# A change to a kernel

A Trainium2 kernel in raw Bass. Each change is traced through the code before it is run; then its result is given, and at the end why.

## The inputs

From the reference program:

~~~python
kernel_name = 'mk_decoder_postln_d1_seqx_r2_d645f7'
~~~

The reference program's inputs, by name, type and shape:

~~~text
x: float32 [32, 100, 512]
ctx_1024: float32 [32, 722, 512]
L0_attn_Wq: float32 [512, 512]
L0_attn_Wk: float32 [512, 512]
L0_attn_Wv: float32 [512, 512]
L0_attn_Wo: float32 [512, 512]
L0_attn_bo: float32 [512]
L0_attn_w: float32 [16]
L0_attn_v: float32 [16]
L0_xattn_Wq: float32 [512, 512]
L0_xattn_bq: float32 [512]
L0_xattn_Wk: float32 [512, 512]
L0_xattn_bk: float32 [512]
L0_xattn_Wv: float32 [512, 512]
L0_xattn_bv: float32 [512]
L0_xattn_Wo: float32 [512, 512]
L0_xattn_bo: float32 [512]
L0_ffn_w_gate: int32 [1536, 512]
L0_ffn_w_up: int32 [1536, 512]
L0_ffn_w_down: int32 [512, 1536]
~~~

## The kernel

This version passes the check below. Parts that the changes do not touch are left out, as marked.

~~~python
from contextlib import ExitStack
import math
import concourse.bass as bass
from concourse import mybir
B, T, S, D, H = 32, 100, 722, 512, 16
HD = D // H
F = 1536
P = 128
KD = D // P
KF = F // P
N = B * T
GT = 640
NG = N // GT
TT = GT // P
HALF = GT // 2
# ... lines 16 to 35 left out
def wait_apart(eng, sem, value, passed):
    wait(eng, sem, value)
    eng.sem_inc(passed, 1)
# ... lines 39 to 50 left out
class Split:
    def __init__(self, sb, name, shape):
        self.parts = [sb(name + "_high", shape, F32R), sb(name + "_low", shape, F32R)]
    def __getitem__(self, part):
        return self.parts[part]
def split_weights(raws, targets, staging, sem_loaded, sem_high, sem_low, present=0):
# ... lines 57 to 59 left out
    def load(sp, which=every):
        for n in which:
            wait(sp, sem_high, KD * (n - 1))
            wait(sp, sem_low, KD * (n - 1))
            sp.dma_start(staging[n % 2], raws[n]).then_inc(sem_loaded[n % 2], 16)
    def high(act, which=every, chunks=range(KD)):
        for n in which:
            for k in chunks:
                wait(act, sem_loaded[n % 2], loaded(n))
                act.activation(targets[n][0][:, k, :], staging[n % 2][:, k, :], ACT.Copy).then_inc(sem_high, 1)
    def low(dve, which=every, chunks=range(KD)):
        for n in which:
            for k in chunks:
                wait(dve, sem_high, KD * n + k + 1)
                wait(dve, sem_loaded[n % 2], loaded(n))
                dve.tensor_tensor(targets[n][1][:, k, :], staging[n % 2][:, k, :],
# ... lines 76 to 82 stand in the diff
    TOTAL = NG * UNITS
    BEFORE = 11
    V_RING = 3
    V_UNIT = (8, 9, 18, 19, 20)
    HH = H // 2
# ... lines 88 to 92 left out
    with ExitStack() as ctx, ExitStack() as of_attention, ExitStack() as of_units, ExitStack() as of_outputs:
        def sb(name, shape, dt=F32):
            return of_attention.enter_context(nc.sbuf_tensor("A_" + name, shape, dt))
        def right(held, name, shape, dt=F32):
            return held.enter_context(nc.sbuf_tensor(name, shape, dt, side="right"))
        def unit_sb(name, shape, dt=F32):
            return right(of_units, "A_" + name, shape, dt)
        def out_sb(name, shape, dt=F32):
            return right(of_outputs, "C_" + name, shape, dt)
        def psum(name):
            return ctx.enter_context(nc.psum_tensor("A_" + name, [P, 512], F32))
        staging = [right(ctx, f"wstage{i}", [P, KD, D]) for i in range(2)]
        ident = cross_w("ident", [P, P], F32)
        minus_half = cross_w("minus_half", [P, 1], F32)
        largest = cross_w("biggest1", [P, 1], F32), cross_w("biggest_all", [P, 1], F32), cross_w("inexact", [P, 1], I32)
        W = [Split(unit_sb, n, [P, KD, D]) for n in ("wq", "wk", "wv")]
# ... lines 109 to 119 left out
        vs = [sb(f"v{i}", [T, D]) for i in range(3)]
# ... lines 121 to 124 left out
        neg_max = sb("neg_max", [T, 2, H])
        rowsum, inv = sb("rowsum", [T, 2, HH]), sb("inv", [T, 2, HH])
# ... lines 127 to 131 left out
        first_loaded = [sem("A_first_loaded0"), sem("A_first_loaded1")]
# ... lines 133 to 137 left out
        next_loaded, consts = sem("A_next_loaded"), sem("A_consts")
# ... lines 139 to 157 left out
        def slot(s, i):
            first, last = units_before(s), units_before(s + 1)
# ... lines 160 to 168 left out
        bo_b, bq_c = out_sb("bo_b", [P, D]), out_sb("bq_c", [P, KD])
        oraw, os = out_sb("oraw", [P, KD, GT]), Split(out_sb, "o", [P, KD, GT])
        xb = out_sb("xb", [P, TT, D])
        r = [out_sb(f"r{i}", [P, D]) for i in range(2)]
        stats = [out_sb(f"stats{i}", [P, 6]) for i in range(2)]
        mv = [out_sb(f"mv{i}", [P, 2]) for i in range(2)]
        var_eps = [out_sb(f"var_eps{i}", [P, 1]) for i in range(2)]
        rstd = [out_sb(f"rstd{i}", [P, 1]) for i in range(2)]
        x1 = out_sb("x1", [P, TT, D])
        x1s = Split(out_sb, "x1s", [P, KD, GT])
        qo = out_sb("qo", [P, KD, GT])
        ints = [out_sb(f"ints{j}", [P, F], I32) for j in range(3)]
        piece_max = out_sb("piece_max", [P, 3])
# ... lines 182 to 187 stand in the diff
        w_loaded_c = [sem("C_w_loaded0"), sem("C_w_loaded1")]
        w_high_c, w_low_c = sem("C_w_high"), sem("C_w_low")
        o_loaded = sem("C_o_loaded")
        o_high, o_low = sem("C_o_high"), sem("C_o_low")
        xb_loaded, xb_done = sem("C_x_loaded"), sem("C_xb_done")
        y_done, r_done, stat_done, mv_done, eps_done = (sem("C_" + n) for n in
                                                        ("y_done", "r_done", "stat_done", "mv_done", "eps_done"))
        rstd_done, x1_done, x1_stored = sem("C_rstd_done"), sem("C_x1_done"), sem("C_x1_stored")
        tx_done, th_done, tl_done = sem("C_t_done"), sem("C_th_done"), sem("C_tl_done")
        q_done, qf_done = sem("C_q_done"), sem("C_qf_done")
        q_stored = sem("C_q_stored")
        int_loaded, int_max = [sem(f"C_int_loaded{j}") for j in range(3)], sem("C_int_max")
        biggest_done = sem("C_biggest_done")
        assert KD <= NG - 1
        with nc.Block() as block:
            c_load, c_high, c_low = split_weights([r.rearrange("(k p) n -> p k n", p=P) for r in raws], norm_w + cross,
                                                  [t[:, :, :] for t in staging], w_loaded_c, w_high_c, w_low_c, present=2)
            @block.sync
            def _(sp):
                x_cols = xT.rearrange("(k p) t -> p k t", p=P)
                tiled = [d.rearrange("(m p) t -> p m t", p=P) for d in (q_d, k_d, o_d)]
                def load_x(g):
# ... lines 210 to 212 left out
                    sp.dma_start(xraw[:, :, :], x_cols[:, :, col(g * GT, GT)]).then_inc(x_loaded, 16)
# ... lines 214 to 302 left out
                for s in range(B + 3):
# ... lines 304 to 317 left out
                    if s == LAST_UNITS + 1:
                        sp.wait_ge(unit_done, TOTAL)
                        for which in range(2):
                            for h in range(2):
                                sp.wait_ge(qk_stored[which][h], 16 * NG)
                        for i in range(V_RING):
                            sp.wait_ge(v_stored[i], 16 * ((TT * NG - i + V_RING - 1) // V_RING))
                        sp.sem_inc(a_freed, 1)
# ... lines 326 to 345 left out
                sp.sem_inc(b_freed, 1)
# ... lines 347 to 349 left out
                for g in range(NG - 1):
                    if g + 2 < NG:
                        load_x1(g + 2)
                    store(g + 1)
                    if g + 3 < NG:
                        load_o(g + 3)
# ... lines 356 to 364 stand in the diff
                pool.memset(ident[:, :], 0.0).then_inc(consts, 1)
                pool.wait_ge(consts, 2)
                pool.affine_select(out=ident[:, :], in_=ident[:, :], compare_op=ALU.not_equal, fill=1.0,
                                   base=0, pattern=[[-1, P]], channel_multiplier=1).then_inc(consts, 1)
                def split_x(g, k):
# ... lines 370 to 374 left out
                    pool.tensor_tensor(xs[g % 2][1][:, k, :], xraw[:, k, :], xs[g % 2][0][:, k, :].bitcast(F32),
                                       ALU.subtract).then_inc(x_low, 1)
# ... lines 377 to 390 left out
                def add_bias(g, i):
                    if i == 0:
                        pool.wait_ge(xb_loaded, 16 * (g + TT))
                    pool.tensor_tensor(xb[:, i, :], xb[:, i, :], bo_b[:, :], ALU.add).then_inc(xb_done, 1)
                pool.memset(minus_half[:, :], -0.5).then_inc(consts, 1)
                second = slice(HALF, GT)
                pool.wait_ge(first_loaded[1], 16)
# ... lines 398 to 400 left out
                pool.tensor_tensor(xs[0][1][:, :, second], xraw[:, :, second], xs[0][0][:, :, second].bitcast(F32),
                                   ALU.subtract).then_inc(x_low, 1)
# ... lines 403 to 414 left out
                for s in range(1, B + 2):
# ... lines 416 to 420 left out
                    for g in range(2, NG):
# ... lines 422 to 425 left out
                for g in range(NG):
                    add_bias(g, 0)
                    add_bias(g, 1)
                    for i in range(TT):
                        n = TT * g + i
                        pool.wait_ge(eps_done, n + 1)
                        wait(pool, x1_done, n - 1)
                        pool.tensor_tensor(rstd[n % 2][:, :], var_eps[n % 2][:, :], minus_half[:, :], ALU.pow)\
# ... lines 434 to 439 stand in the diff
                    if n == 0:
                        act.wait_ge(wq_loaded[k], 16)
                        tile = slice(k * P, (k + 1) * P)
                        act.activation(W[0][0][:, :, tile], staging[0][:, :, tile], ACT.Copy).then_inc(w_high, 1)
                        return
                    raw = (staging[1], wv_raw)[n - 1]
                    act.wait_ge(w_loaded[n], 16)
                    act.activation(W[n][0][:, k, :], raw[:, k, :], ACT.Copy).then_inc(w_high, 1)
# ... lines 448 to 454 left out
                def take_unit(u):
                    g, r = divmod(u, UNITS)
                    act.wait_ge(unit_done, u + 1)
                    if r in V_UNIT:
                        n = TT * g + V_UNIT.index(r)
                        wait(act, v_stored[n % V_RING], 16 * (n // V_RING))
                        act.activation(v_out[n % V_RING][:, :], ps_u[u % 3][:, 0:D], ACT.Copy).then_inc(unit_out, 1)
# ... lines 462 to 465 left out
                    act.activation(qk_out[which][h][:, m, :], ps_u[u % 3][:, 0:HALF], ACT.Copy).then_inc(unit_out, 1)
                def exps(b, half):
                    act.wait_ge(max_done, 2 * b + half + 1)
                    wait(act, inv_done, 2 * (b - 1) + half + 1)
                    for i in range(HH):
                        h = HH * half + i
                        head = e[b % 2][0:T, h, 0:T]
                        act.activation(head, head, ACT.Exp, bias=neg_max[:, b % 2, h:h + 1],
                                       accum_out=rowsum[:, half, i:i + 1]).then_inc(exp_done, 1)
                def take_result(b):
                    act.wait_ge(pv_done, b + 1)
                    wait(act, o_stored[b % 2], 16 * (b // 2))
                    act.activation(oo[b % 2][:, :, :], ps_o[:, :].rearrange("p (m t) -> p m t", m=QUADS)[:, :, 0:T],
                                   ACT.Copy).then_inc(o_done, 1)
# ... lines 480 to 491 left out
                for k in range(KD):
                    act.activation(xs[0][0][:, k, 0:HALF], xraw[:, k, 0:HALF], ACT.Copy).then_inc(first_high, 1)
# ... lines 494 to 503 left out
                for s in range(B + 3):
# ... lines 505 to 521 left out
                    if s == B + 1:
                        c_high(act, [1])
                for i in range(TT):
                    high_o(1, i)
                for g in range(NG):
                    for i in range(TT):
                        high_x1(g, i)
                    if g + 2 < NG:
                        for i in range(TT):
                            high_o(g + 2, i)
                    if g == 0:
# ... lines 533 to 538 stand in the diff
                    for k in range(KD):
                        dve.wait_ge(w_high, KD * n + k + 1)
                        if n == 0:
                            dve.wait_ge(wq_loaded[k], 16)
                            tile = slice(k * P, (k + 1) * P)
                            dve.tensor_tensor(W[0][1][:, :, tile], staging[0][:, :, tile],
                                              W[0][0][:, :, tile].bitcast(F32), ALU.subtract).then_inc(w_low, 1)
                            continue
                        raw = (staging[1], wv_raw)[n - 1]
                        dve.wait_ge(w_loaded[n], 16)
                        dve.tensor_tensor(W[n][1][:, k, :], raw[:, k, :], W[n][0][:, k, :].bitcast(F32),
                                          ALU.subtract).then_inc(w_low, 1)
                def table_arguments(m):
                    if m == 0:
                        dve.wait_ge(rows_loaded, 32)
                        dve.wait_ge(consts, 1)
# ... lines 555 to 709 left out
            def _(pe):
# ... lines 711 to 767 left out
                def project_q(g):
                    pe.wait_ge(tl_done, TT * (g + 1))
                    for u in range(QU):
                        n, m, h = QU * g + u, u // 2, u % 2
                        wait(pe, qf_done, n - 3)
                        products(pe, ps_q[u % 4][:, 0:HALF], SPLIT, KD,
                                 lambda a, k: norm_w[1][a][:, k, m * P:(m + 1) * P],
                                 lambda b, k: x1s[b][:, k, h * HALF:(h + 1) * HALF]).then_inc(q_done, 1)
                def between(s, i):
                    if s == B + 1 and i > 1:
                        if i == 2:
                            pe.wait_ge(w_low_c, KD)
# ... lines 780 to 786 left out
                pe.wait_ge(consts, 3)
# ... lines 788 to 803 left out
                for g in range(NG):
                    for i in range(TT):
                        transpose_x1(g, i)
                        if g + 1 < NG:
                            project_o(g + 1, i)
# ... lines 809 to 815 stand in the diff
    PARTS = 3
    PART = -(-S // PARTS)
    BANK_HALF = 256
    HALVES = ((0, 362), (362, S))
# ... lines 820 to 823 left out
    RUN = ST * 32
# ... lines 825 to 832 left out
    SLOTS = 4
    RESULT_AT = {1: QUADS * B - 2, 5: QUADS * B - 1}
    TURNED_FREE = {5: QUADS * B - 2, 16: QUADS * B - 1}
# ... lines 836 to 842 stand in the diff
        class Region:
            def __init__(self, start, end):
                self.at, self.end = start, end
            def __call__(self, name, shape, dt=F32):
                held = nc.alloc_sbuf_tensor_at(name, shape, dt, offset=self.at)
                self.at += -(-4 * math.prod(shape[1:]) // 32) * 32
                assert self.at <= self.end
                return held
        rest_size = 104576
        rest_at = (nc.sbuf_usable_end - rest_size) // 32 * 32
# ... lines 853 to 859 stand in the diff
        qraw = rest("D_qraw", [P, QUADS, T])
        qs = rest("D_queries", [P, QUADS, BLOCKS, 32])
        vs = [rest("D_values0", [P, ST, D]), None]
        e = [rest(f"D_e{i}", [P, 2, ST * P]) for i in range(2)]
        turned = [rest(f"D_turned{i}", [P, BLOCKS, 4, RUN]) for i in range(2)]
        vs[1] = rest("D_values1", [P, ST, D])
        pT = [rest(f"D_pT{i}", [P, BLOCKS, 4, RUN]) for i in range(2)]
        oo = [rest(f"D_o{i}", [P, QUADS, T]) for i in range(2)]
        bk_c, bv_c = rest("D_bk_c", [P, KD]), rest("D_bv_c", [P, KD])
        neg_max, rowsum, inv = (rest("D_" + n, [P, 4]) for n in ("neg_max", "rowsum", "inv"))
        middle = Region(middle_at, rest_at)
        acts = Split(middle, "E_acts", [P, KD, GT])
        acts_raw = Region(middle.at - 4 * KD * GT, middle.at)("E_acts_raw", [P, KD, GT])
        wos = Split(middle, "E_wo", [P, KD, D])
        wo_raw = Region(middle.at - 4 * KD * D, middle.at)("E_wo_raw", [P, KD, D])
        bo_b = middle("E_bo_b", [P, D])
        x1b = [middle(f"E_x1b{i}", [P, D]) for i in range(2)]
        first_x1 = [*x1b, None, None, middle("E_x1_last", [P, D])]
        r = {"a": middle("E_r_a", [P, D])}
        y = [middle(f"E_y{i}", [P, D]) for i in range(2)]
        first_x1[2:4] = y
        stats = {n: middle("E_stats_" + n, [P, 6]) for n in "ab"}
        mv = {n: middle("E_mv_" + n, [P, 2]) for n in "ab"}
        var_eps = {n: middle("E_var_eps_" + n, [P, 1]) for n in "ab"}
        rstd = {n: middle("E_rstd_" + n, [P, 1]) for n in "ab"}
        EARLY = 5
        PIECES = 3 * KD
        first = Region(low, middle_at)
        oraw = first("E_oraw", [P, KD, GT])
        x2 = first("E_x2", [P, TT, D])
        r["b"] = first("E_r_b", [P, D])
        gated = [first(f"E_gated{i}", [P, HALF]) for i in range(2)]
        early_at = first.at
        hidden = Region(rest_at, nc.sbuf_usable_end)
        hs = Split(hidden, "E_hidden", [P, KF, GT])
        late_at = hidden.at
        def weights(name, dt):
            early, late = Region(early_at, middle_at), Region(late_at, nc.sbuf_usable_end)
            return [(early if n < EARLY else late)(f"E_{name}{n}", [P, F], dt) for n in range(PIECES)]
        w_int, w_f32, w_f32r = weights("w_int", I32), weights("w_f32", F32), weights("w_f32r", F32R)
        with ExitStack() as of_attention:
            ps_s = of_attention.enter_context(nc.psum_tensor("D_ps_s", [P, 4 * PARTS * BANK_HALF], F32))
        of_head = ps_s[:, :].rearrange("p (h a c) -> p h a c", h=4, a=PARTS)
        def psum(name):
            return ctx.enter_context(nc.psum_tensor(name, [P, 512], F32))
        ps_t = [psum(f"E_ps_t{i}") for i in range(2)]
        ps_g, ps_u = [psum(f"E_ps_g{i}") for i in range(2)], [psum(f"E_ps_u{i}") for i in range(2)]
        with ExitStack() as of_attention:
            ps_p = [of_attention.enter_context(nc.psum_tensor(f"D_ps_p{i}", [P, 512], F32)) for i in range(2)]
# ... lines 909 to 915 stand in the diff
        s_done, max_done, exp_done = sem("D_s_done"), sem("D_max_done"), sem("D_exp_done")
        left_bank = sem("D_left_bank")
        inv_done, turn_done = sem("D_inv_done"), sem("D_turn_done")
# ... lines 919 to 924 left out
        def moved_count(quad):
            return 16 * BLOCKS * BLOCKS * (quad // QUADS + 1)
        def moved_sem(quad):
            return moved[quad % QUADS]
# ... lines 929 to 943 left out
        turn, unit_count, before = {}, {}, []
# ... lines 945 to 975 left out
        y_done, t_done, th_done, tl_done = (sem("E_" + n) for n in ("y_done", "t_done", "th_done", "tl_done"))
        gu_done, silu_done, h_done, hh_done, hl_done = (sem("E_" + n) for n in
                                                        ("gu_done", "silu_done", "h_done", "hh_done", "hl_done"))
        d_done = sem("E_d_done")
        sum_done = {n: sem("E_sum_" + n) for n in "ab"}
        stat_done = {n: sem("E_stat_" + n) for n in "ab"}
        mv_done = {n: sem("E_mv_" + n) for n in "ab"}
        eps_done = {n: sem("E_eps_" + n) for n in "ab"}
        rstd_done = {n: sem("E_rstd_" + n) for n in "ab"}
        normed = {n: sem("E_norm_" + n) for n in "ab"}
# ... lines 986 to 989 left out
        def groups(eng, body):
            body(0)
            with eng.Fori(1, NG - 1) as g:
# ... lines 993 to 995 left out
        def piece(n):
            if n < 2 * KD:
                return (w_gate, w_up)[n % 2].rearrange("(k p) n -> p k n", p=P)[:, :, n // 2 * FC:(n // 2 + 1) * FC]
            k = (n - 2 * KD) * (KF // KD)
            return w_down[k * P:(k + KF // KD) * P, :].rearrange("(a p) n -> p a n", p=P)
        def split_before(g):
            return KD + TT * (g - 1) if isinstance(g, int) else g * TT + (KD - TT)
        def x1_rows(g, i):
            return (x1b[i % 2] if later(g) else first_x1[i])[:, :]
# ... lines 1005 to 1013 stand in the diff
                o_rows = o_d.rearrange("(m p) t -> p m t", p=P)
                q_rows = cq_d.rearrange("(m p) t -> p m t", p=P)
                def load_ctx(b, k):
                    wait(sp, c_low, KD * b + k - 1)
                    sp.dma_start(craw[k % 2][:, :], c_rows[b, :, k, :]).then_inc(c_loaded[k % 2], 16)
# ... lines 1019 to 1024 left out
                def move(quad):
                    sp.wait_ge(turn_done, 4 * quad + 4)
                    wait(sp, pv_done, quad - 1)
                    for d in range(1, BLOCKS):
                        for a in (0, 2, 1, 3):
                            j = (a + d) % BLOCKS
                            sp.dma_start(pT[quad % 2][32 * j:32 * (j + 1), a, :, :],
                                         turned[quad % 2][32 * a:32 * (a + 1), j, :, :]).then_inc(moved_sem(quad), 16)
                eo_rows = o_d.rearrange("(k p) t -> p k t", p=P)
                def load_o(g):
                    if later(g):
                        sp.wait_ge(o_low, split_before(g))
                    sp.dma_start(oraw[:, :, :], eo_rows[:, :, col(g * GT, GT)]).then_inc(o_loaded, 16)
# ... lines 1038 to 1051 left out
                def load_first_outputs():
                    sp.wait_ge(u_done, max(unit_count[i] for i in unit_count if i[1] == B - 2))
                    sp.wait_ge(c_low, KD * B)
                    sp.dma_start(wo_raw[:, :, :], wo.rearrange("(k p) n -> p k n", p=P)).then_inc(wo_loaded, 16)
                    for par in range(2):
                        sp.wait_ge(stored[par], 16 * (GT * 2 // T // 2 + 1))
                    sp.dma_start(acts_raw[:, :, :], eo_rows[:, :, 0:GT]).then_inc(o_loaded, 16)
# ... lines 1059 to 1071 stand in the diff
                        move(QUADS * b - 1)
                    if b + 2 < B:
                        load_ctx(b + 2, 0)
                        load_ctx(b + 2, 1)
# ... lines 1076 to 1081 left out
                    if b + 2 < B:
                        load_ctx(b + 2, 2)
# ... lines 1084 to 1087 left out
                sp.dma_start(bo_b[:, :], bo.rearrange("(a n) -> a n", a=1).broadcast_to([P, D])).then_inc(bo_loaded, 16)
                for i in range(TT):
                    sp.dma_start(first_x1[i][:, :], x1_d[col(i * P, P), :]).then_inc(x1_loaded[i % 2], 16)
# ... lines 1091 to 1122 left out
            def _(pool):
# ... lines 1124 to 1133 left out
                def split_piece(b, k):
# ... lines 1135 to 1137 left out
                    pool.tensor_copy(cs[b % 2][0][:, k, :], craw[k % 2][:, :]).then_inc(c_high, 1)
                    pool.wait_ge(c_high, KD * b + k + 1)
                    pool.tensor_tensor(cs[b % 2][1][:, k, :], craw[k % 2][:, :],
                                       cs[b % 2][0][:, k, :].bitcast(F32), ALU.subtract).then_inc(c_low, 1)
                last = QUADS * B - 1
                def add_bias(g, i):
# ... lines 1144 to 1148 left out
                    pool.tensor_tensor(rows, rows, bo_b[:, :], ALU.add).then_inc(x1b_done, 1)
# ... lines 1150 to 1154 left out
                def low_h(g):
                    for u in range(HU):
# ... lines 1157 to 1163 left out
                        cols = slice(h * HALF, (h + 1) * HALF)
                        pool.tensor_tensor(hs[1][:, c, cols], gated[u % 2][:, :], hs[0][:, c, cols].bitcast(F32),
                                           ALU.subtract).then_inc(hl_done, 1)
                def low_of(target, source, sem_high, k, sem_low):
                    pool.wait_ge(sem_high, k + 1)
                    pool.tensor_tensor(target[1][:, k, :], source[:, k, :], target[0][:, k, :].bitcast(F32),
                                       ALU.subtract).then_inc(sem_low, 1)
                def body(g):
                    low_h(g)
                    for i in range(TT):
# ... lines 1174 to 1185 stand in the diff
                for s in range(-PAIRS, MAIN):
                    if s >= 0:
                        normalise_first(s)
# ... lines 1189 to 1192 left out
                    if s >= MAIN - 2:
                        for k in range(2):
                            low_of(acts, acts_raw, o_high, 2 * (s - MAIN + 2) + k, o_low)
# ... lines 1196 to 1214 left out
            def _(act):
                def take_keys(b, u):
# ... lines 1217 to 1219 left out
                    act.activation(ks[:, m, first:end], bank("k", b, u)[:, 0:end - first], ACT.Identity,
                                   bias=bk_c[:, m:m + 1]).then_inc(k_done, 1)
                def take_values(b, i):
# ... lines 1223 to 1226 left out
                    act.activation(vs[b % 2][0:rows, i, :], bank("v", b, i)[0:rows, 0:D], ACT.Copy).then_inc(v_done, 1)
                def exps(n):
                    act.wait_ge(max_done, 2 * (n // 2) + 2)
                    wait(act, turn_done, 2 * (n // 2) - 2)
                    act.activation(e[n // 2 % 2][:, n % 2, 0:PARTS * PART].rearrange("p (a c) -> p a c", a=PARTS),
                                   parts_of(n), ACT.Exp, bias=neg_max[:, n % 4:n % 4 + 1],
                                   accum_out=rowsum[:, n % 4:n % 4 + 1]).then_inc(exp_done, 1)
                def normalise_second(s):
                    act.wait_ge(inv_done, 2 * s + 2)
                    head = e[s % 2][:, 1, 0:S]
                    act.activation(head, head, ACT.Copy, scale=inv[:, 2 * (s % 2) + 1:2 * (s % 2) + 2])\
                       .then_inc(norm_done[1], 1)
                def move_diagonal(s):
                    quad = s // 2 - 1
                    act.wait_ge(turn_done, 4 * quad + 4)
                    wait(act, pv_done, quad - 1)
                    for a in ((0, 2), (1, 3))[s % 2]:
# ... lines 1244 to 1252 stand in the diff
                    if s >= STEPS:
                        move_diagonal(s)
                        return
# ... lines 1256 to 1268 left out
                def high_o(g):
# ... lines 1270 to 1272 left out
                    for i in range(TT):
                        cols = slice(i * P, (i + 1) * P)
                        act.activation(acts[0][:, :, cols], oraw[:, :, cols], ACT.Copy).then_inc(o_high, 1)
# ... lines 1276 to 1345 left out
            def _(dve):
# ... lines 1347 to 1351 left out
                def inverse(n):
                    dve.wait_ge(exp_done, n + 1)
                    wait(dve, norm_done[n % 2], n // 2 - 1)
                    dve.reciprocal(inv[:, n % 4:n % 4 + 1], rowsum[:, n % 4:n % 4 + 1]).then_inc(inv_done, 1)
                def turn_blocks(s, h):
                    quad = s // 2
                    dve.wait_ge(norm_done[h], s + 1)
                    if quad > 1:
                        dve.wait_ge(moved_sem(quad - 2), moved_count(quad - 2))
                    dve.transpose(turned[quad % 2][:, :, 2 * (s % 2) + h, :].rearrange("p j (t r) -> p t j r", r=32),
                                  e[s % 2][:, h, :].rearrange("p (t j r) -> p t j r", j=BLOCKS, r=32))\
                       .then_inc(turn_done, 1)
                def take_result(quad):
                    b, m = quad // QUADS, quad % QUADS
                    dve.wait_ge(pv_done, quad + 1)
                    if m == 0:
                        wait(dve, stored[b % 2], 16 * (b // 2))
                    dve.tensor_scalar(oo[b % 2][:, m, :], bank("o", quad, 0)[:, 0:T], bv_c[:, m:m + 1], None, ALU.add)\
# ... lines 1370 to 1380 stand in the diff
                dve.tensor_scalar(inexact[:, :], biggest_all[:, :], EXACT, None, ALU.is_gt).then_inc(flagged, 1)
                def maxima(s):
                    maximum(2 * s)
# ... lines 1384 to 1396 left out
                def add_and_stats(name, n, add):
# ... lines 1398 to 1400 left out
                    dve.bn_stats(stats[name][:, :], r[name][:, :]).then_inc(stat_done[name], 1)
                    wait_apart(dve, stat_done[name], n + 1, passed)
                    dve.bn_aggr(mv[name][:, :], stats[name][:, :]).then_inc(mv_done[name], 1)
# ... lines 1404 to 1406 left out
                def normalise(name, n, dst):
                    dve.wait_ge(rstd_done[name], n + 1)
                    dve.tensor_scalar(dst, r[name][:, :], mv[name][:, 0:1], rstd[name][:, 0:1],
                                      ALU.subtract, ALU.mult).then_inc(normed[name], 1)
                def second_sum(g, i):
                    n = TT * g + i
                    dve.wait_ge(y_done, n + 1)
# ... lines 1414 to 1493 left out
            def _(pe):
                def keys_unit(b, u):
                    m, (first, end) = u // 2, HALVES[u % 2]
                    if u == 0:
                        pe.wait_ge(c_low, KD * (b + 1))
                    wait_bank(pe, "k", b, u)
                    products(pe, bank("k", b, u)[:, 0:end - first], SPLIT, KD,
                             lambda a, k: W[0][a][:, k, m * P:(m + 1) * P],
                             lambda a, k: cs[b % 2][a][:, k, first:end]).then_inc(u_done, 1)
                def values_unit(b, i):
                    rows = P if i < ST - 1 else LAST
                    wait_bank(pe, "v", b, i)
                    products(pe, bank("v", b, i)[0:rows, 0:D], SPLIT, KD,
                             lambda a, k: cs[b % 2][a][:, k, i * P:i * P + rows],
# ... lines 1508 to 1513 stand in the diff
                    def part(j, a):
                        first, end = a * PART, min(a * PART + PART, S)
                        rows = slice(HD * j, HD * (j + 1))
                        return pe.matmul(of_head[:, j, a, 0:end - first],
                                         qs[rows, m, :, :].rearrange("p a q -> p (a q)"), ks[rows, m, first:end],
# ... lines 1519 to 1525 left out
                    pe.wait_ge(left_bank, 2 * (quad + 1))
# ... lines 1527 to 1529 left out
                def weighted_sum(quad):
                    b, m = quad // QUADS, quad % QUADS
                    pe.wait_ge(moved_sem(quad), moved_count(quad))
                    if m == 0:
                        pe.wait_ge(v_done, ST * (b + 1))
                    wait_bank(pe, "o", quad, 0)
                    out = bank("o", quad, 0)
                    for i in range(ST):
                        for j in range(4):
                            c = m * P + j * HD
                            last = pe.matmul(out[HD * j:HD * (j + 1), 0:T], vs[b % 2][:, i, c:c + HD],
# ... lines 1541 to 1547 stand in the diff
                    if later(g):
                        pe.wait_ge(o_low, split_before(g) + i + 1)
                    elif i == 0:
# ... lines 1551 to 1553 left out
                        pe.wait_ge(v_done, ST * B)
                        pe.wait_ge(o_done, TAIL)
                    wait(pe, sum_done["a"], n)
                    products(pe, ps_y[:, :], SPLIT, KD, lambda a, k: acts[a][:, k, i * P:(i + 1) * P],
                             lambda a, k: wos[a][:, k, :]).then_inc(y_done, 1)
# ... lines 1559 to 1566 left out
                def feed_forward(w, view):
                    both = ((0, 0), (0, 1))
                    def gate_and_up(g):
                        for u in range(HU):
# ... lines 1571 to 1574 left out
                            if u == 0:
                                pe.wait_ge(tl_done, TT * g + (HALF + P - 1) // P)
# ... lines 1577 to 1642 left out
def build_decoder(nc, x, xT, ctxT, a_wq, a_wk, a_wv, a_wo, a_bo, a_w, a_v,
                  x_wq, x_bq, x_wk, x_bk, x_wv, x_bv, x_wo, x_bo, w_gate, w_up, w_down, out):
    with ExitStack() as ctx:
        def sem(name):
            return ctx.enter_context(nc.semaphore(name))
        def dram(name, shape):
            return nc.dram_tensor(name, shape, F32, kind="Internal").ap()
        passed = sem("passed")
        q_d, k_d, v_d = dram("self_q", [D, N]), dram("self_k", [D, N]), dram("self_v", [N, D])
        o_d, x1_d = dram("self_o", [D, N]), dram("x1", [N, D])
        cq_d, co_d = dram("cross_q", [D, N]), dram("cross_o", [D, N])
        biggest = ctx.enter_context(nc.sbuf_tensor("biggest", [P, 3], F32))
        with ExitStack() as outer:
# ... lines 1656 to 1662 stand in the diff
           L0_xattn_Wq, L0_xattn_bq, L0_xattn_Wk, L0_xattn_bk, L0_xattn_Wv, L0_xattn_bv, L0_xattn_Wo, L0_xattn_bo,
           L0_ffn_w_gate, L0_ffn_w_up, L0_ffn_w_down):
    import numpy as np
    import concourse.bacc as bacc
    from concourse.bass_utils import run_bass_kernel_spmd
    def columns(bias):
        return np.asarray(bias).reshape(KD, P).T
    tokens = np.asarray(x).reshape(N, D)
    given = {
        "x": tokens, "xT": tokens.T, "ctxT": np.asarray(ctx_1024).transpose(0, 2, 1),
        "a_wq": L0_attn_Wq, "a_wk": L0_attn_Wk, "a_wv": L0_attn_Wv, "a_wo": L0_attn_Wo, "a_bo": L0_attn_bo,
# ... lines 1674 to 1691 left out
~~~

## The check

Each version is built for the chip and then run in the instruction-level simulator with its race detector on. The run must end, and the outputs must be finite and agree with the reference within bounds. A version can fail by a data race, a semaphore race, a deadlock, NaN or inf, wrong values, a read of memory that it has not written, or a refusal by the build. The simulator fills memory that was never written with NaN and refuses most reads of bytes that still belong to an earlier tile. The race detector takes semaphore waits and drains, with what follows from them, as order. Queue order serves between TensorE's matmuls and transposes, except in the row-tile case below; on another engine it does not order a compute instruction's write after an earlier compute instruction's read, whatever the distance. It also counts as data races, when nothing orders them, two engines on one PSUM bank and 32-partition quadrant, reads included; two matmuls from different row tiles of one tiling mode into one bank and quadrant; and two Pool instructions in which different Q7 cores both read or both write the same 16 partitions, the cores being counted from each operand's start partition. A wait on an engine's compute instruction covers its earlier compute instructions. Most reads of SBUF or PSUM bytes last written under another tensor's name are refused, padding included.

## Change 1, to the kernel above

~~~diff
--- before.py
+++ after.py
@@ -76,7 +76,7 @@
                                   targets[n][0][:, k, :].bitcast(F32), ALU.subtract).then_inc(sem_low, 1)
     return load, high, low
 def phase_self_attention(nc, sem, passed, xT, wq, wk, wv, w, v, q_d, k_d, v_d, o_d, x, bo, bq, x1_d, cq_d, raws, cross_w,
-                         w_gate, w_up, w_down, biggest):
+                         w_gate, w_up, w_down, biggest, ctxT):
     next_w = raws[0:2]
     HALVES = 2 * KD
     UNITS = 2 * HALVES + TT
@@ -182,6 +182,11 @@
         norm_w = [Split(lambda n, shape, dt: right(of_outputs, n, shape, dt), n, [P, KD, D]) for n in ("self_wo", "cross_wq")]
         of_attention.close()
         cross = [Split(cross_w, n, [P, KD, D]) for n in ("cross_wk", "cross_wv")]
+        ctx_at = nc.sbuf_base + 2 * 4 * KD * S
+        ctx0 = Split(lambda n, shape, dt: nc.alloc_sbuf_tensor_at(n, shape, dt, offset=ctx_at + (n[-3:] == "low") * 4 * KD * S),
+                     "D_ctx0", [P, KD, S])
+        ctx0_raw = [staging[k // 2][:, :, :].rearrange("p k n -> p (k n)")[:, k % 2 * S:(k % 2 + 1) * S] for k in range(KD)]
+        ctx0_loaded, ctx0_high, ctx0_low = sem("C_ctx0_loaded"), sem("C_ctx0_high"), sem("C_ctx0_low")
         ps_y, ps_tx = ps_a, [ps_s[:, 0, :], ps_s[:, 1, :]]
         ps_q = [ps_s[:, 2, :], ps_s[:, 3, :], ps_t[:, :], ps_o[:, :]]
         b_loaded = sem("C_b_loaded")
@@ -356,9 +361,13 @@
                     store_q(g)
                     if g + 1 < KD:
                         load_ints(g + 1)
+                    if g == 2:
+                        sp.wait_ge(w_low_c, 4 * KD)
+                        for k in range(KD):
+                            sp.dma_start(ctx0_raw[k], ctxT.rearrange("b (k p) t -> b p k t", p=P)[0, :, k, :])\
+                              .then_inc(ctx0_loaded, 16)
+                sp.wait_ge(x1_stored, 16 * NG)
                 store_q(NG - 1)
-                sp.wait_ge(x1_stored, 16 * NG)
-                sp.wait_ge(q_stored, 64 * NG)
             @block.gpsimd
             def _(pool):
                 pool.iota(dist_i[:, :], [[-1, T]], base=0, channel_multiplier=1).then_inc(consts, 1)
@@ -434,6 +443,11 @@
                             .then_inc(rstd_done, 1)
                         if i + 2 < TT:
                             add_bias(g, i + 2)
+                for k in range(KD):
+                    pool.wait_ge(ctx0_high, k + 1)
+                    pool.tensor_tensor(ctx0[1][:, k, :], ctx0_raw[k], ctx0[0][:, k, :].bitcast(F32), ALU.subtract)\
+                        .then_inc(ctx0_low, 1)
+                pool.wait_ge(ctx0_low, KD)
             @block.scalar
             def _(act):
                 def high_w(n, k):
@@ -533,6 +547,12 @@
                         act.wait_ge(b_freed, 1)
                         act.wait_ge(pv_done, B)
                         c_high(act, [2, 3])
+                act.wait_ge(ctx0_loaded, 16 * KD)
+                act.wait_ge(y_done, TT * NG)
+                act.wait_ge(biggest_done, 3 * KD)
+                for k in range(KD):
+                    act.activation(ctx0[0][:, k, :], ctx0_raw[k], ACT.Copy).then_inc(ctx0_high, 1)
+                act.wait_ge(ctx0_high, KD)
             @block.vector
             def _(dve):
                 def low_w(n):
@@ -809,7 +829,7 @@
                     if g == 0:
                         pe.wait_ge(w_low_c, 2 * KD)
                     project_q(g)
-    return cross, ident, minus_half, *largest
+    return cross, ident, minus_half, *largest, ctx0, q_stored
 def phase_cross_and_feed_forward(nc, sem, passed, ctxT, cq_d, held, bk, bv, o_d, x1_d, wo, bo, w_gate, w_up, w_down, biggest, out):
     ST = -(-S // P)
     LAST = S - (ST - 1) * P
@@ -836,7 +856,7 @@
     FC = F // KD
     CONVERT_AT = {0: (2,), 1: (3,), 2: (4,), 9: (5,), 11: (6,), 13: (7,), 15: (8,), 17: (9,), 19: (10,), 21: (11,)}
     with ExitStack() as ctx:
-        W, ident, minus_half, biggest1, biggest_all, inexact = held
+        W, ident, minus_half, biggest1, biggest_all, inexact, ctx0, q_stored = held
         every_weight = 2 * 2 * KD * D * 4
         one_ctx = 2 * KD * S * 4
         low = nc.sbuf_base - every_weight
@@ -853,7 +873,8 @@
         inputs = Region(nc.sbuf_base, rest_at)
         cs = [None, Split(inputs, "D_ctx1", [P, KD, S])]
         middle_at = inputs.at
-        cs[0] = Split(inputs, "D_ctx0", [P, KD, S])
+        cs[0] = ctx0
+        inputs.at += one_ctx
         craw = [inputs(f"D_craw{i}", [P, S]) for i in range(2)]
         rest = Region(rest_at, nc.sbuf_usable_end)
         ks = rest("D_keys", [P, QUADS, S])
@@ -909,7 +930,6 @@
         ps_d, ps_y = psum("E_ps_d"), psum("E_ps_y")
         b_loaded, consts = sem("D_b_loaded"), sem("D_consts")
         c_loaded = [sem("D_c_loaded0"), sem("D_c_loaded1")]
-        first_loaded = [sem(f"D_first_loaded{k}") for k in range(KD)]
         c_high, c_low = sem("D_c_high"), sem("D_c_low")
         q_loaded, q_done = sem("D_q_loaded"), sem("D_q_done")
         u_done, k_done, v_done = sem("D_u_done"), sem("D_k_done"), sem("D_v_done")
@@ -1005,9 +1025,6 @@
         def place(t, n):
             return t[n][:, :].rearrange("p (k n) -> p k n", n=FC if n < 2 * KD else D)
         with nc.Block() as block:
-            spare = vs[1][:, :, :].rearrange("p a n -> p (a n)")
-            first_raw = [craw[0][:, :], craw[1][:, :], spare[:, 0:S], spare[:, S:2 * S]]
-            assert 2 * S <= (ST - 1) * D
             @block.sync
             def _(sp):
                 c_rows = ctxT.rearrange("b (k p) t -> b p k t", p=P)
@@ -1059,13 +1076,14 @@
                 def load_weights(n):
                     wait(sp, int_done, n - SLOTS + 1)
                     sp.dma_start(place(w_int, n), piece(n)).then_inc(int_loaded[n % SLOTS], 16)
-                for k in range(KD):
-                    sp.dma_start(first_raw[k], c_rows[0, :, k, :]).then_inc(first_loaded[k], 16)
                 sp.dma_start(bk_c[:, :], bk).then_inc(b_loaded, 16)
                 sp.dma_start(bv_c[:, :], bv).then_inc(b_loaded, 16)
+                load_ctx(1, 0)
+                load_ctx(1, 1)
+                sp.wait_ge(q_stored, 64 * NG)
                 load_q(0)
-                for k in range(KD):
-                    load_ctx(1, k)
+                load_ctx(1, 2)
+                load_ctx(1, 3)
                 for b in range(B - 1):
                     load_q(b + 1)
                     if b > 0:
@@ -1174,12 +1192,12 @@
                         add_bias(g + 1, i)
                         rstd_of("b", TT * g + i)
                         rstd_of("a", TT * (g + 1) + i)
+                pool.wait_ge(q_stored, 64 * NG)
                 for i in range(2):
                     pool.memset(e[i][:, :, S:ST * P], 0.0).then_inc(consts, 1)
                     pool.memset(vs[i][:, ST - 1, :], 0.0).then_inc(consts, 1)
                 pool.memset(qs[:, :, :, :], 0.0).then_inc(consts, 1)
                 pool.wait_ge(consts, 6)
-                pool.wait_ge(c_low, KD)
                 pool.wait_ge(all_max, 1)
                 pool.partition_all_reduce(biggest_all[:, :], biggest1[:, :], P, bass.bass_isa.ReduceOp.max)\
                     .then_inc(all_max, 1)
@@ -1244,9 +1262,8 @@
                         rows = slice(32 * a, 32 * (a + 1))
                         act.dma_start(pT[quad % 2][rows, a, :, :], turned[quad % 2][rows, a, :, :])\
                            .then_inc(moved_sem(quad), 16)
-                for k in range(KD):
-                    act.wait_ge(first_loaded[k], 16)
-                    act.activation(cs[0][0][:, k, :], first_raw[k], ACT.Copy).then_inc(c_high, 1)
+                act.sem_inc(c_high, KD)
+                act.wait_ge(q_stored, 64 * NG)
                 act.wait_ge(consts, 6)
                 act.wait_ge(b_loaded, 32)
                 def step(s):
@@ -1370,11 +1387,7 @@
                        .then_inc(o_done, 1)
                 dve.tensor_reduce(biggest1[:, :], biggest[:, :], AX.X, ALU.max).then_inc(all_max, 1)
                 dve.memset(of_head[:, :, PARTS - 1, PART - 1:PART], FAR).then_inc(consts, 1)
-                for k in range(KD):
-                    dve.wait_ge(c_high, k + 1)
-                    dve.wait_ge(first_loaded[k], 16)
-                    dve.tensor_tensor(cs[0][1][:, k, :], first_raw[k], cs[0][0][:, k, :].bitcast(F32),
-                                      ALU.subtract).then_inc(c_low, 1)
+                dve.sem_inc(c_low, KD)
                 dve.wait_ge(b_loaded, 32)
                 dve.wait_ge(consts, 6)
                 dve.wait_ge(all_max, 2)
@@ -1508,6 +1521,8 @@
                              lambda a, k: W[1][a][:, k, :]).then_inc(u_done, 1)
                 def scores(quad):
                     b, m = quad // QUADS, quad % QUADS
+                    if quad == 0:
+                        pe.wait_ge(consts, 6)
                     pe.wait_ge(q_done, quad + 1)
                     pe.wait_ge(k_done, KU * b + 2 * m + 2)
                     wait(pe, exp_done, 4 * quad)
@@ -1541,7 +1556,6 @@
                                              pT[quad % 2][:, :, j, 32 * i:32 * i + QB],
                                              start=(i == 0), stop=(i == ST - 1), tile_position=(0, HD * j))
                     last.then_inc(pv_done, 1)
-                pe.wait_ge(consts, 6)
                 last = QUADS * B - 1
                 def project_o(g, i):
                     n = TT * g + i
@@ -1656,7 +1670,7 @@
             def cross_w(name, shape, dt):
                 return outer.enter_context(nc.sbuf_tensor(name, shape, dt))
             held = phase_self_attention(nc, sem, passed, xT, a_wq, a_wk, a_wv, a_w, a_v, q_d, k_d, v_d, o_d, x, a_bo,
-                                        x_bq, x1_d, cq_d, (a_wo, x_wq, x_wk, x_wv), cross_w, w_gate, w_up, w_down, biggest)
+                                        x_bq, x1_d, cq_d, (a_wo, x_wq, x_wk, x_wv), cross_w, w_gate, w_up, w_down, biggest, ctxT)
             phase_cross_and_feed_forward(nc, sem, passed, ctxT, cq_d, held, x_bk, x_bv, co_d, x1_d, x_wo, x_bo,
                                          w_gate, w_up, w_down, biggest, out)
 def kernel(x, ctx_1024, L0_attn_Wq, L0_attn_Wk, L0_attn_Wv, L0_attn_Wo, L0_attn_bo, L0_attn_w, L0_attn_v,
~~~

### Trace

1. The hunks, in order.
- The signature gains `ctxT`.
- `ctx0` (high and low) is placed at `ctx_at`, with `ctx0_raw` as views of `staging` and three new semaphores.
- SP loads four context pieces at `g == 2`. The final `q_stored` wait goes, and the `x1_stored` wait moves before `store_q(NG - 1)`.
- Pool subtracts into `ctx0[1]`, and Act copies into `ctx0[0]`.
- `ctx0` and `q_stored` are returned and unpacked. `cs[0]` becomes `ctx0`, and `inputs.at` advances by `one_ctx`.
- `first_loaded`, `spare` and `first_raw` go.
- SP's prologue is reordered around a `q_stored` wait.
- Pool gains a `q_stored` wait and loses its `c_low` wait.
- Act and DVE replace the batch 0 split by `sem_inc(c_high, KD)` and `sem_inc(c_low, KD)`.
- PE's `consts` wait moves into `scores(0)`.
- The caller passes `ctxT`.

2. Do the addresses agree across phases? KD = 4 and S = 722. One half is 4*4*722 = 11552 bytes, which is 361*32, so Region rounding adds nothing. `ctx_at` is `sbuf_base` + 8*4*722 = +23104. In the second phase `D_ctx1` takes 23104 bytes from the same base, and `one_ctx` is 23104. The suffix test `n[-3:] == "low"` puts the low half at +34656. The cross weights are allocated before `ctx_at` is computed, and `low = nc.sbuf_base - every_weight` expects them there. The layouts match.

3. Are the staging views in bounds? A staging tile has KD*D = 2048 elements per partition, and a view ends at 2*722 = 1444. Pieces 0 and 1 use tile 0, and pieces 2 and 3 use tile 1. SP waits `w_low_c` for 16, every low-part subtraction of the four weights. Those follow the high copies through `sem_high`, so the old staging reads are finished. Act waits for 64 on `ctx0_loaded`, the total of four DMAs, so partial completions cannot satisfy it. This closes.

4. What lies under `ctx0` while the first phase still runs? The printed right-side allocations are summed with 32-byte slots:
- staging 16384, `bo_b` 2048, `bq_c` 32, `oraw` 10240, `os` 20480;
- `xb` 10240, `r` 4096, eight small tiles 256, `x1` 10240, `x1s` 20480;
- `qo` 10240, `ints` 18432, `piece_max` 32, `norm_w` 32768.
The sum is 155968 bytes.

5. How far is the usable end above `sbuf_base`? The Trainium skill gives about 208 KiB usable, 212992 bytes. The left side holds `biggest`, `ident`, four small tiles and 32768 bytes of cross weights, about 33.4 KB. The distance is therefore near 179.5 KB. As a cross-check, the middle Region needs about 51456 bytes after +23104, and rest needs 104576. That is at least about 179136, so the estimate is consistent.

6. The right side's lower edge is then near +23.5 KB. With right-side tensors placed downward in allocation order, the last allocated are lowest. `cross_wq` occupies roughly +23.5 KB to +40 KB, and `self_wo` lies above it to about +56 KB. `ctx0` covers +23104 to +46208. It lies over nearly all of `cross_wq`, both halves, and over part of `self_wo`. The tensor at a fixed offset is a fresh name over live weights, so only waits can protect them.

7. Who last reads those weights? `project_o(g + 1, i)` reads `self_wo`. Its last call is project_o(4, 4), inside PE iteration g = 3, giving `y_done` = 25. `project_q(g)` reads `norm_w[1]`, which is `cross_wq`: `lambda a, k: norm_w[1][a][:, k, m * P:(m + 1) * P]`. Its last call is project_q(4), after the five g = 4 transposes. It comes after `y_done` = 25 in PE order.

8. Which waits precede Act's write? They are `ctx0_loaded` 64, `y_done` TT*NG = 25 and `biggest_done` 12. The SP load is issued at g = 2 and says nothing of project_q(4). `y_done` 25 covers self_wo but is met before project_q(4). Act's own high_x1(4, 4) precedes that projection too, since `project_q` waits `tl_done`, which depends on the split of x1. No printed wait on `q_done` or `qf_done` stands before `act.activation(ctx0[0][:, k, :], ...)`.

9. Could `biggest_done` cover it? Its DVE increments are in lines left out. The pieces are loaded through `load_ints(g + 1)` with the last at g = 2, so nothing printed ties the twelfth reduction to q of g = 4. If DVE takes the last q units before that reduction, the reads would be covered. That remains possible but unseen. A wait meant for `ints` alone does not give the order.

10. The consequence is that Act may write `ctx0[0]` over `cross_wq` while project_q(4) reads it. Pool's `ctx0[1]`, after `ctx0_high`, also covers cross_wq's high half. PE and Act are separate engines, so this is an unordered read and write of the same SBUF bytes. Late projections could also read bytes last written under `D_ctx0`.

11. Is the delayed q store safe? `qo` lies from usable_end - 104736 to -94496, and `rest_at` is near -104576. It overlaps the start of `D_keys`, which Act writes after `q_stored` 320. `bk_c` and `bv_c` lie much later in rest. SP waits for the full 320 before `load_q(0)`, so the DRAM read also follows the store. Pool waits before its rest memsets. `craw` lies below `qo`. This closes for the printed accesses.

12. Do the direct semaphore increments break counts? Pool's batch 1 wait for `c_high` 5 needs Act's 4 and Pool's 1 together. SP's `load_ctx(1, 0)` and `(1, 1)` wait 3 and 4 on `c_low`, supplied by DVE's 4. A Pool increment of `c_low` follows such a load, hence follows DVE's increment. No early satisfaction is found. Both halves of `ctx0` were completed by Act and Pool before the first phase ended.

13. PE may begin keys before `consts` is 6. `scores(0)` waits `consts` before touching `ps_s`. The bank table for the first units is left out, so no conflict is claimed there. Operands remain legal: Pool reads SBUF only, and the copies write F32R as before.

14. The leading fault is Act's write to `ctx0` over `cross_wq`, because the printed waits end at the last output projection and not at the last query projection. The left-out DVE order is the main doubt. The forecast is a data race on SBUF, met before any value comparison.

Verdict before the run: it fails with a data race (chance of passing: 42 in 100).

### Result

The version failed with a data race.

~~~text
RaceCondition: Single-core race (core 0)
READ(cross_wq_low) without proper synchronization with prior op WRITE(D_ctx0_high_49) which is Activation instruction #737, but this READ is only synchronized with Activation instructions through #736.
Prior Instruction I-2661 : ACT Activation wait:S[C_biggest_done]>=12 out=[dt.float32r@D_ctx0_high_49_set:[[2888, 128], [1, 722]]] in=[dt.float32@wstage0_set:[[2048, 128], [1, 722]], 0, 1, 0] func=ActivationFunctionType.Copy  update:S[C_ctx0_high]++1
Current Instruction I-7876 :  PE Matmult out=[dt.float32@A_ps_s_set+1024:[[2048, 128], [1, 320]]] in=[dt.float32r@C_x1s_high_set:[[2560, 128], [1, 320]], dt.float32r@cross_wq_low_set:[[2048, 128], [1, 128]]] start_tensor_calc=False stop_tensor_calc=False tile_size=(128, 128) tile_position=(0, 0) 
~~~

## Trying a fix

Step 8 found this fault: Activation #737 writes `D_ctx0_high` after its wait of 12 on `C_biggest_done`, while PE's I-7876 in `project_q` still reads `cross_wq_low`. Act must wait for all 40 `q_done` increments; Pool's low half then follows through `ctx0_high`.

~~~diff
--- before.py
+++ after.py
@@ -550,4 +550,5 @@
                 act.wait_ge(ctx0_loaded, 16 * KD)
                 act.wait_ge(y_done, TT * NG)
+                act.wait_ge(q_done, HALVES * NG)
                 act.wait_ge(biggest_done, 3 * KD)
                 for k in range(KD):
~~~

With `HALVES` 8 and `NG` 5 the wait needs 40, the last product of `project_q(4)`, so both weights have been read before `ctx0` is written. Act's printed loop has no part in emptying the query banks, so a deadlock is unlikely. The remaining risk is a second fault in the next phase, where PE now starts keys before `consts` is 6 and the bank table is left out. Chance of passing: 83 in 100.

The patched version passed the check.

The run confirms that Act's wait on `q_done` closes the race; the patched version was not run on a chip. It cures the fault. The 40 rests on `QU`, set in left-out lines and likely 8. Act's `y_done` wait is now redundant, since PE issues the last output projection before `project_q(4)`. What the patch takes away is overlap of Act's copies with those last query projections, which the shared bytes forbid.

## Why change 1 failed

The deciding rule is the Trainium skill's architecture page: engines run independently, and unsynchronised access to the same memory is a real hazard. In the kernel before change 1, batch 0 was split in the second block, after this one ended, so no split could meet a projection. A chip could project with context data as weights; not run.

The trace in hindsight. Steps 6 to 8 decided it: overlap by address, then `y_done` 25 met before `project_q(4)`. The sums recount: 155968 bytes on the right, 33440 on the left, edge near +23400.

Step 10 is false in "also covers cross_wq's high half". By the same sums that half is near +31600 to +39800, and `ctx0[1]` starts at +34656, so it covers about 5150 of its 8192 bytes; `ctx0[0]` takes the rest. Step 6's "nearly all of `cross_wq`" is too low: by the same sums `ctx0` starts about 300 bytes below `cross_wq` and covers all of it.

The first run settles step 9's doubt, which rested on left-out DVE lines: `biggest_done` gave no such order. Steps 5 and 6 assumed the usable size and downward placement; the reported pair supports the overlap. The patched version's pass supports steps 11 to 13, whose later accesses the first failure had left untested.

To carry over. When a buffer is placed at a fixed offset to fill it in an earlier phase, sum that phase's allocations from both ends to see which live tensors it overlaps. For each of them, check that the write is ordered, by a wait of its own or through other waits, after the last access, and not only after a count that an earlier stage reaches.
